# A change to a kernel

A Trainium2 kernel in raw Bass. Each change is traced through the code before it is run; then its result is given, and at the end why.

## The inputs

From the reference program:

~~~python
kernel_name = 'mk_recurrent_d2_jaxref_r8_e2d2df'
~~~

The reference program's inputs, by name, type and shape:

~~~text
L0_attn_x: float32 [2, 2048, 128]
L0_attn_Wq: float32 [128, 128]
L0_attn_bq: float32 [128]
L0_attn_Wk: float32 [128, 128]
L0_attn_bk: float32 [128]
L0_attn_Wv: float32 [128, 128]
L0_attn_bv: float32 [128]
L0_attn_Wo: float32 [128, 128]
L0_attn_bo: float32 [128]
L0_attn_rw: float32 [16, 8, 64]
L0_ffn_Wg: float32 [128, 8]
L0_ffn_W1: float32 [8, 128, 256]
L0_ffn_b1: float32 [8, 256]
L0_ffn_W2: float32 [8, 256, 128]
L0_ffn_b2: float32 [8, 128]
L1_attn_rope_cos: float32 [508, 4]
L1_attn_rope_sin: float32 [508, 4]
L1_attn_wq: float32 [128, 128]
L1_attn_wk: float32 [128, 128]
L1_attn_wv: float32 [128, 128]
L1_attn_wo: float32 [128, 128]
L1_attn_q_norm_w: float32 [8]
L1_attn_k_norm_w: float32 [8]
L1_ffn_Wg: float32 [128, 8]
L1_ffn_bg: float32 [8]
L1_ffn_W1: float32 [8, 128, 512]
L1_ffn_W2: float32 [8, 512, 128]
~~~

## The kernel

This version passes the check below. Parts that the changes do not touch are left out, as marked.

~~~python
from contextlib import ExitStack
import concourse.bass as bass
from concourse import mybir
F32 = mybir.dt.float32
BF16 = mybir.dt.bfloat16
ALU = mybir.AluOpType
ACT = mybir.ActivationFunctionType
X_AXIS = mybir.AxisListType.X
P = 128
BATCH, SEQ, D = 2, 2048, 128
TOK = BATCH * SEQ
TILES = TOK // P
CHUNK = 512
CHUNKS = TOK // CHUNK
TPC = CHUNK // P
HEADS = 16
DK = D // HEADS
PAIRS = HEADS // 2
# ... lines 19 to 22 left out
PARTS = 3
# ... lines 24 to 33 left out
HEAD_ROWS = 64
SHIFT = 32
# ... lines 36 to 38 left out
def bc(ap, shape):
    return ap.to_broadcast(shape)
def stage_semaphores(k, ctx, stage, again=False):
    nc, taken = k.nc, []
    if not again:
        return lambda name: k.whole.enter_context(nc.semaphore(stage + name))
    def clear(failed, *_):
        if failed:
            return
        with nc.Block() as block:
            @block.gpsimd
            def _(pool):
                for semaphore in taken:
                    pool.sem_clear(semaphore)
    def sem(name):
        taken.append(ctx.enter_context(nc.semaphore(stage + name)))
        return taken[-1]
    ctx.push(clear)
    return sem
def constants(k, pool):
    cleared = k.cleared
    for ap, value in k.clear:
        pool.memset(ap, value).then_inc(k.rw_cleared, 1)
    pool.memset(k.ident[:, :], 0.0).then_inc(cleared, 1)
    pool.memset(k.identb[:, :], 0.0).then_inc(cleared, 1)
    pool.memset(k.ones[:, :], 1.0)
    pool.memset(k.before[:, :], 1.0).then_inc(cleared, 1)
# ... lines 66 to 75 stand in the diff
    for m in (k.ident, k.identb):
# ... lines 77 to 88 stand in the diff
    pool.wait_ge(cleared, n + 2)
    for e in range(EXPERTS):
        pool.memset(k.weight_rank[:, e:e + 1], float(EXPERTS - e))
    k.identities_cleared = n + 2
def normalise(k, tag, Wg, wait_gate, rows=None, load=None, x_dram=None):
    nc = k.nc
    x, xnT, bank = k.x, k.xnT, k.bank
    with ExitStack() as ctx:
        sem = stage_semaphores(k, ctx, f"{tag}_")
        xc = ctx.enter_context(nc.sbuf_tensor(f"{tag}_centred", [P, TILES, D], F32))
        sq = rows if rows is not None else ctx.enter_context(nc.sbuf_tensor(f"{tag}_squares", [P, TILES, D], F32))
        st = ctx.enter_context(nc.sbuf_tensor(f"{tag}_stats", [P, 5, TILES], F32))
        total, mean, var, root, rstd = (st[:, i, :] for i in range(5))
        summed, centred, squared, varred, rooted, scaled, normed, turned, evacuated = (
            sem(n) for n in ("summed", "centred", "squared", "varred", "rooted", "scaled", "normed",
                             "turned", "evacuated"))
        block = ctx.enter_context(nc.Block())
# ... lines 106 to 109 left out
            def _(sp):
                if x_dram is not None:
                    k.load_gate(sp)
                    x_tiles = x_dram.rearrange("b (t p) d -> p (b t) d", p=P)
                    for g in range(GROUPS):
                        sp.dma_start(x[:, tiles(g), :], x_tiles[:, tiles(g), :]).then_inc(k.x_in[g], 16)
                load(sp)
        @block.vector
        def _(dve):
            def centre(g):
                if x_dram is not None:
                    dve.wait_ge(k.x_in[g], 16)
                nc.vector.tensor_reduce(total[:, tiles(g)], x[:, tiles(g), :], X_AXIS, ALU.add).then_inc(summed, 1)
                dve.wait_ge(summed, 2 * g + 1)
                nc.vector.tensor_scalar(mean[:, tiles(g)], total[:, tiles(g)], 1.0 / D, None, ALU.mult).then_inc(summed, 1)
                dve.wait_ge(summed, 2 * g + 2)
                nc.vector.tensor_tensor(xc[:, tiles(g), :], x[:, tiles(g), :],
                                        bc(mean[:, tiles(g)].unsqueeze(2), [P, GT, D]), ALU.subtract).then_inc(centred, 1)
            def variance(g):
                dve.wait_ge(squared, g + 1)
                nc.vector.tensor_reduce(total[:, tiles(g)], sq[:, tiles(g), :], X_AXIS, ALU.add).then_inc(varred, 1)
                dve.wait_ge(varred, 2 * g + 1)
                nc.vector.tensor_scalar(var[:, tiles(g)], total[:, tiles(g)], 1.0 / D, LN_EPS, ALU.mult, ALU.add).then_inc(varred, 1)
                dve.wait_ge(rooted, g + 1)
                nc.vector.reciprocal(rstd[:, tiles(g)], root[:, tiles(g)]).then_inc(scaled, 1)
# ... lines 135 to 140 left out
        def _(pool):
            if x_dram is not None:
                constants(k, pool)
            for g in range(GROUPS):
                pool.wait_ge(scaled, g + 1)
                nc.gpsimd.tensor_tensor(sq[:, tiles(g), :], xc[:, tiles(g), :],
                                        bc(rstd[:, tiles(g)].unsqueeze(2), [P, GT, D]), ALU.mult).then_inc(normed, 1)
        @block.scalar
        def _(act):
            def square(g):
                act.wait_ge(centred, g + 1)
                nc.scalar.activation(sq[:, tiles(g), :], xc[:, tiles(g), :], ACT.Square).then_inc(squared, 1)
            def evacuate(g):
                for c in (2 * g, 2 * g + 1):
                    act.wait_ge(turned, c + 1)
                    nc.scalar.activation(xnT[:, c * CHUNK:(c + 1) * CHUNK], bank[:, 1 + c % 7, :], ACT.Copy).then_inc(evacuated, 1)
            square(0)
            for g in range(GROUPS):
                if g + 1 < GROUPS:
                    square(g + 1)
                act.wait_ge(varred, 2 * g + 2)
                nc.scalar.activation(root[:, tiles(g)], var[:, tiles(g)], ACT.Sqrt).then_inc(rooted, 1)
                if g:
                    evacuate(g - 1)
            evacuate(GROUPS - 1)
        @block.tensor
        def _(pe):
            if x_dram is not None:
                pe.wait_ge(k.cleared, k.identities_cleared)
            for g in range(GROUPS):
                pe.wait_ge(normed, g + 1)
                for c in (2 * g, 2 * g + 1):
                    if c >= 7:
                        pe.wait_ge(evacuated, c - 6)
                    for t in range(TPC):
                        mm = nc.tensor.transpose(bank[:, 1 + c % 7, t * P:(t + 1) * P], sq[:, c * TPC + t, :], k.ident[:, :])
                    mm.then_inc(turned, 1)
                if g == 0:
                    wait_gate(pe)
                for c in (2 * g, 2 * g + 1):
                    pe.wait_ge(evacuated, c + 1)
                    for t in range(c * TPC, (c + 1) * TPC):
                        nc.tensor.matmul(bank[:, LOGIT, t * EXPERTS:(t + 1) * EXPERTS], xnT[:, t * P:(t + 1) * P], Wg[:, :],
                                         start=True, stop=True)
def keys_and_routing(k, w, r0, rows, sorted_dram, qT, num_w, den_w, corrections):
    nc = k.nc
    xnT, bank = k.xnT, k.bank
    with ExitStack() as ctx:
        sem = stage_semaphores(k, ctx, "kr_", again=True)
        sb = lambda name, shape, dt=F32: ctx.enter_context(nc.sbuf_tensor(f"kr_{name}", shape, dt))
# ... lines 191 to 205 left out
        at = sb("at", [P, SLOT_TILES0])
# ... lines 207 to 209 left out
            sem(n) for n in ("cleared", "q_ready", "k_ready", "v_ready", "q_out", "k_out", "v_out", "feat_ready",
                             "feat_out", "kv_done", "kv_taken", "kvT_ready", "weights_out", "sums_ready", "sums_out",
                             "stepped", "exp_ready", "exped", "hot_ready", "counted", "slot_ready"))
        scattered = k.whole.enter_context(nc.semaphore("kr_scattered"))
        block = ctx.enter_context(nc.Block())
        COUNT_BANK, P_BANK, F_BANK, KV_BANK = 0, 1, 3, 7
        U = TILES // 2
# ... lines 217 to 220 left out
        def _(sp):
            k.load_late_weights(sp)
        @block.gpsimd
        def _(pool):
            pool.memset(v[:, :, :, 2 * DK + 1:32], 0.0).then_inc(cleared, 1)
            pool.memset(v[:, :, :, 2 * DK:2 * DK + 1], 1.0).then_inc(cleared, 1)
            pool.memset(eps[:, :], EPS).then_inc(cleared, 1)
            pool.memset(num_w[:, :, :, :], 0.0).then_inc(cleared, 1)
            pool.memset(den_w[:, :, :, :], 0.0).then_inc(cleared, 1)
            pool.wait_ge(k.zeros0_stored, 16 * ZERO_STORES)
            for i in range(2):
                pool.wait_ge(slot_ready, i + 1)
                for t in range(TILES):
                    pool.indirect_dma_start(sorted_dram, bass.IndirectOffsetOnAxis(ap=r0.slot[i][:, t:t + 1], axis=0),
                                            rows[:, t, :], None).then_inc(scattered, 16)
            pool.wait_ge(scattered, 16 * 2 * TILES)
        @block.tensor
        def _(pe):
# ... lines 239 to 290 left out
            for u in range(U):
                if u % 2 == 0 and u // 2 + 1 < CHUNKS:
                    project(u // 2 + 1)
                if u == 1:
                    pe.wait_ge(hot_ready, 1)
                    flat = mask[:, :, :].rearrange("p t e -> p (t e)")
# ... lines 297 to 339 left out
        def _(dve):
# ... lines 341 to 354 left out
            def weights(b):
                dve.wait_ge(kvT_ready, b + 1)
                turned = bank[:, COUNT_BANK, 2 * b * P:(2 * b + 2) * P].rearrange("p (j s e) -> p j s e", s=2, e=32)
# ... lines 358 to 360 left out
                for s in range(2):
                    cols = slice(2 * DK * s, 2 * DK * (s + 1))
# ... lines 363 to 472 left out
def sorted_pairs_of_experts(k, WB, r0, sorted_dram, made_dram):
    nc = k.nc
    bank = k.bank
    R = 3
    HB = HIDDEN0 // P
    FROM = (0, 4, 12, 24, 36, 48, 60, 68, SLOT_TILES0)
    NG = len(FROM) - 1
    NT = SLOT_TILES0 // TPC
    TR = 3
    with ExitStack() as ctx:
        sem = stage_semaphores(k, ctx, "ep_", again=True)
        sb = lambda name, shape, dt=F32: ctx.enter_context(nc.sbuf_tensor(f"ep_{name}", shape, dt))
# ... lines 485 to 491 left out
        block = ctx.enter_context(nc.Block())
        H_BANK, Y_BANK, T_BANK = 0, 3, 6
        dram_tiles = lambda d, g: d[FROM[g] * P:FROM[g + 1] * P, :].rearrange("(j p) d -> p j d", p=P)
        group = lambda g: slots[:, FROM[g]:FROM[g + 1], :]
        W2_AT, B1_AT, B2_AT = HIDDEN0, HIDDEN0 + HB * D, HIDDEN0 + HB * D + HB
        @block.sync
        def _(sp):
            for g in range(NG):
                sp.dma_start(group(g), dram_tiles(sorted_dram, g)).then_inc(x_in[g], 16)
            for g in range(NG):
                sp.wait_ge(y_out, FROM[g + 1])
                sp.dma_start(dram_tiles(made_dram, g), group(g)).then_inc(made_stored, 16)
            sp.wait_ge(made_stored, 16 * NG)
# ... lines 505 to 543 left out
        def _(dve):
            k.wait_late(dve)
            def fetch(j):
                at = dve.value_load(r0.weight_at[0:1, j:j + 1], min_val=0, max_val=(EXPERTS - 1) * STRIDE0)
                nc.vector.tensor_copy(wt[:, j % R, :], WB[:, bass.ds(at, STRIDE0)]).then_inc(w_ready, 1)
            for j in range(R - 1):
                fetch(j)
            for j in range(SLOT_TILES0):
                if j + R - 1 < SLOT_TILES0:
                    if j:
                        dve.wait_ge(y_out, j)
                    fetch(j + R - 1)
                dve.wait_ge(y_ready, j + 1)
                dve.wait_ge(x_turned, j // TPC + 1)
                nc.vector.tensor_tensor(slots[:, j, :], bank[:, Y_BANK + j % R, 0:D], wt[:, j % R, B2_AT:B2_AT + D], ALU.add).then_inc(y_out, 1)
        @block.scalar
        def _(act):
            def take(n):
                act.wait_ge(x_turned, n + 1)
                if n >= TR:
                    act.wait_ge(h_ready, (n - TR + 1) * TPC)
                nc.scalar.activation(slotsT[:, n % TR, :], bank[:, T_BANK + n % 2, :], ACT.Copy).then_inc(xT_out, 1)
            def relu(j):
                u = j % R
                act.wait_ge(h_ready, j + 1)
                if j >= R:
                    act.wait_ge(y_ready, j - R + 1)
                for i in range(HB):
                    nc.scalar.activation(hT[:, u, i * P:(i + 1) * P], bank[:, H_BANK + u, i * P:(i + 1) * P], ACT.Relu,
                                         bias=wt[:, u, B1_AT + i:B1_AT + i + 1]).then_inc(h_out, 1)
            take(0)
            take(1)
            relu(0)
            for j in range(SLOT_TILES0):
                if j % TPC == 1 and j // TPC + 2 < NT:
                    take(j // TPC + 2)
                if j + 1 < SLOT_TILES0:
                    relu(j + 1)
def queries_and_gate(k, w, r0, made_dram, qT, num_w, den_w, corrections, y):
    nc = k.nc
    bank = k.bank
    with ExitStack() as ctx:
        sem = stage_semaphores(k, ctx, "qg_", again=True)
        sb = lambda name, shape, dt=F32: ctx.enter_context(nc.sbuf_tensor(f"qg_{name}", shape, dt))
# ... lines 588 to 591 left out
        product = sb("product", [P, 2, CHUNK])
        gathered = [k.whole.enter_context(nc.semaphore(f"qg_gathered{n}")) for n in range(CHUNKS)]
        (feat_ready, feat_out, sums_ready, den_out, inverted, out_ready, s_ready, s_out, scaled, summed, gate_ready, gated, added) = (
            sem(n) for n in ("feat_ready", "feat_out", "sums_ready", "den_out", "inverted", "out_ready", "s_ready", "s_out",
                             "scaled", "summed", "gate_ready", "gated", "added"))
        block = ctx.enter_context(nc.Block())
        F_BANK, N_BANK, D_BANK, S_BANK = 0, 4, 6, 7
        @block.gpsimd
        def _(pool):
            for t in range(TILES):
                for i in range(2):
                    pool.indirect_dma_start(y[i][:, t, :], None, made_dram,
                                            bass.IndirectOffsetOnAxis(ap=r0.slot[i][:, t:t + 1], axis=0)).then_inc(gathered[t // TPC], 16)
        @block.tensor
        def _(pe):
# ... lines 607 to 615 left out
            def sums(n, s):
# ... lines 617 to 683 left out
        def _(dve):
# ... lines 685 to 705 left out
            def add(n):
                flat = lambda a: a[:, n * TPC:(n + 1) * TPC, :].rearrange("p t d -> p (t d)")
# ... lines 708 to 720 left out
PLACES = (((0, 0), (8, 0), (16, 1), (24, 1), (48, 0), (56, 2)),
          ((0, 0), (8, 1), (16, 0), (24, 1), (48, 2), (56, 0)))
LOADS = 2 * (len(PLACES[0]) + 1), 2 * len(PLACES[1])
SLOT_GROUPS = ((0, 13), (13, 26), (26, TILES), (TILES, SLOT_TILES))
def load_rows(k, eng, U, pair, i, done):
    to = (k.queries, k.keys)[i][pair % 2]
    b, p = divmod(pair, PAIRS)
    for h in range(2):
        of = slice(2 * DK * p + DK * h, 2 * DK * p + DK * (h + 1))
        for place, part in PLACES[i]:
            at = h * HEAD_ROWS + place
            eng.dma_start(to[at:at + DK, :], U[of, i, part, b * SEQ:(b + 1) * SEQ]).then_inc(done, 16)
        if i == 0:
            at = h * HEAD_ROWS + SHIFT
            eng.dma_start(to[at:at + PARTS, :], k.zeros[0:PARTS, :].bitcast(BF16)).then_inc(done, 16)
def route_and_operands(k, w, bg, rows, r, sorted_dram, slots_of, U, V):
    nc = k.nc
    bank, xnT = k.bank, k.xnT
    TG = 2
    COLS = TG * P
    NG = TOK // COLS
    GB = SEQ // COLS
    ROPED = TPC // TG
    R = 2
    QK = 2 * D
    with ExitStack() as ctx:
        sem = stage_semaphores(k, ctx, "ro_")
        sb = lambda name, shape, dt=F32: ctx.enter_context(nc.sbuf_tensor(f"ro_{name}", shape, dt))
# ... lines 749 to 756 left out
        at = sb("at", [P, SLOT_TILES])
# ... lines 758 to 775 left out
        block = ctx.enter_context(nc.Block())
        wide = [P, TILES, EXPERTS]
        NW = TILES * EXPERTS
        SUM_BANK, COUNT_BANK = 6, 7
# ... lines 780 to 785 left out
        turns = lambda g: g % GB >= GB - ROPED
        turned_until = lambda g: g // GB * ROPED + g % GB - (GB - ROPED) + 1
        @block.sync
        def _(sp):
            sp.wait_ge(scattered, 16 * TILES)
            for i, (a, b) in enumerate(SLOT_GROUPS):
                sp.dma_start(slots_of(a, b), sorted_dram[a * P:b * P, :].rearrange("(j p) d -> p j d", p=P)).then_inc(k.slots_in[i], 16)
        @block.gpsimd
        def _(pool):
            pool.wait_ge(k.zeros_stored, 16 * 8)
            pool.wait_ge(slot_ready, 1)
            for t in range(TILES):
                pool.indirect_dma_start(sorted_dram, bass.IndirectOffsetOnAxis(ap=r.slot[:, t:t + 1], axis=0),
                                        rows[:, t, :], None).then_inc(scattered, 16)
        @block.tensor
        def _(pe):
# ... lines 802 to 831 left out
            flat = hot[:, :, :].rearrange("p t e -> p (t e)")
# ... lines 833 to 883 left out
        def _(dve):
# ... lines 885 to 951 left out
            for i in range(2):
                for odd in range(2):
                    of = bc(norm[:, i * D + odd:i * D + DK:2].unsqueeze(1), [P, TPC, DK // 2])
# ... lines 955 to 1014 left out
def sorted_experts(k, tag, W1, W2, r, made_dram, slots_of, slotsT, U):
    nc = k.nc
    bank = k.bank
    HB = r.hidden // P
    R = 3
    with ExitStack() as ctx:
        sem = stage_semaphores(k, ctx, f"{tag}_")
        sb = lambda name, shape, dt=F32: ctx.enter_context(nc.sbuf_tensor(f"{tag}_{name}", shape, dt))
# ... lines 1023 to 1028 left out
        block = ctx.enter_context(nc.Block())
# ... lines 1030 to 1037 left out
        def _(sp):
            sp.wait_ge(rows_ready, 4)
            for pair in range(2):
                for i in range(2):
                    load_rows(k, sp, U, pair, i, (k.q_loaded, k.k_loaded)[i][pair])
            for a, b in SLOT_GROUPS:
                sp.wait_ge(y_out, b)
                sp.dma_start(made_dram[a * P:b * P, :].rearrange("(j p) d -> p j d", p=P), slots_of(a, b)).then_inc(k.made_stored, 16)
            sp.wait_ge(k.made_stored, 16 * len(SLOT_GROUPS))
# ... lines 1047 to 1088 left out
        def _(pool):
            for par in range(2):
                pool.memset(k.queries[par][:, :], 0.0).then_inc(rows_cleared, 1)
                pool.memset(k.keys[par][:, :], 0.0).then_inc(rows_cleared, 1)
                pool.memset(k.values[par][:, :, :, DK + 1:32], 0.0).then_inc(rows_cleared, 1)
                pool.memset(k.values[par][:, :, :, DK:DK + 1], 1.0).then_inc(rows_cleared, 1)
            pool.wait_ge(rows_cleared, 8)
            for par in range(2):
                pool.memset(k.keys[par][SHIFT:SHIFT + PARTS, :], 1.0).then_inc(rows_ready, 1)
                pool.memset(k.keys[par][HEAD_ROWS + SHIFT:HEAD_ROWS + SHIFT + PARTS, :], 1.0).then_inc(rows_ready, 1)
        @block.vector
        def _(dve):
            dve.wait_ge(k.experts_in, 32)
            for j in range(SLOT_TILES):
                u = j % R
                at = dve.value_load(r.weight_at[0:1, j:j + 1], min_val=0, max_val=(EXPERTS - 1) * r.hidden)
                if j >= R:
                    dve.wait_ge(y_ready, j - R + 1)
                nc.vector.tensor_copy(w1[:, u, :], W1[:, bass.ds(at, r.hidden)]).then_inc(w1_ready, 1)
                nc.vector.tensor_copy(w2[:, u, :], W2[:, bass.ds(at, HB * D)]).then_inc(w2_ready, 1)
        @block.scalar
        def _(act):
            def take(n):
# ... lines 1112 to 1114 left out
                cols = len(in_turn(n)) * P
                at = n % TR * CHUNK
                nc.scalar.activation(slotsT[:, at:at + cols], bank[:, T_BANK + n % T_BANKS, 0:cols], ACT.Copy).then_inc(xT_out, 1)
# ... lines 1118 to 1122 left out
            def keep(j):
                act.wait_ge(y_ready, j + 1)
                act.wait_ge(x_turned, j // TPC + 1)
                nc.scalar.activation(slot(j), bank[:, Y_BANK + j % R, 0:D], ACT.Copy).then_inc(y_out, 1)
            take(0)
            take(1)
            relu(0)
            for j in range(SLOT_TILES):
                if j % TPC == 1 and j // TPC + 2 < NT:
                    take(j // TPC + 2)
# ... lines 1133 to 1139 stand in the diff
    QC = SEQ // CHUNK
# ... lines 1141 to 1147 stand in the diff
    R = 3
    MR = 4 // WIDE
    S_BANK, M_BANK, O_BANK = 0, 3, 7
    PR = 16
# ... lines 1152 to 1159 stand in the diff
        sb = lambda name, shape, dt=F32: ctx.enter_context(nc.sbuf_tensor(f"at_{name}", shape, dt))
        queries, keys, values = k.queries, k.keys, k.values
        probs = k.shared[:, :].rearrange("p (n t) -> p n t", n=PR)
        tops = sb("tops", [P, 2, 2 * TPC, PER_TILE])
# ... lines 1164 to 1177 stand in the diff
        keys_of = lambda s: s // G * 2 + s % 2
        maximum_of = lambda a: (1 - head_of(a), a // (2 * QC), a // G * 2 % QC + a % 2)
        head_rows = lambda h: slice(h * HEAD_ROWS, (h + 1) * HEAD_ROWS)
        unit_bank = lambda u: M_BANK + u % MR * WIDE
# ... lines 1182 to 1201 stand in the diff
            def before_copy():
                pool.sem_inc(copy_allowed, 1)
            def load(pair):
                before_copy()
                for h in range(2):
                    at = pair * 2 * DK + h * DK
                    nc.gpsimd.tensor_copy(values[pair % 2][:, :, h, 0:DK], V[:, :, at:at + DK]).then_inc(v_loaded, 1)
            def parts(m):
                pool.wait_ge(neg_ready, m + 1)
                if m:
                    pool.wait_ge(shiftT_ready, m)
                of = lambda i: shift[:, :, :].rearrange("p t (h r) -> p h t r", h=2)[:, :, :, SHIFT + i]
# ... lines 1214 to 1216 left out
                nc.gpsimd.tensor_copy(of(0), src).then_inc(shift_step, 1)
                pool.wait_ge(shift_step, 4 * m + 1)
                nc.gpsimd.tensor_tensor(rest[0], src, of(0), ALU.subtract).then_inc(shift_step, 1)
                pool.wait_ge(shift_step, 4 * m + 2)
                before_copy()
                nc.gpsimd.tensor_copy(of(1), rest[0]).then_inc(shift_step, 1)
                pool.wait_ge(shift_step, 4 * m + 3)
                nc.gpsimd.tensor_tensor(rest[1], rest[0], of(1), ALU.subtract).then_inc(shift_step, 1)
# ... lines 1225 to 1238 stand in the diff
            for n in range(NCHUNKS):
# ... lines 1240 to 1247 stand in the diff
                    load(pair + 1)
                if pair >= NPAIRS - 2:
# ... lines 1250 to 1256 stand in the diff
            def free_bank(kind, n, s=0):
                turn = turn_of[kind, n, s]
                if turn >= R:
# ... lines 1260 to 1269 stand in the diff
                if a == 0 and c == 0:
                    for i, loaded in enumerate((q_loaded, k_loaded)):
                        pe.wait_ge(loaded[pair % 2], 16 * LOADS[i] * (pair // 2 + 1))
                u = m * UNITS + a // WIDE
                if a % WIDE == 0 and u >= MR:
                    pe.wait_ge(m_out, u - MR + 1)
                rows = head_rows(h)
                at = (c * TPC + qt) * P
                mm = nc.tensor.matmul(bank[:, unit_bank(u) + a % WIDE, :], queries[pair % 2][rows, at:at + P],
                                      keys[pair % 2][rows, kb * CHUNK:(kb + 1) * CHUNK], start=True, stop=True)
                if a % WIDE == WIDE - 1:
                    mm.then_inc(m_ready, 1)
            def shifts(m):
                pe.wait_ge(shift_ready, m + 1)
                free_bank("shifts", m)
                out = bank[:, bank_of("shifts", m), :].bitcast(BF16)
                for t in range(TPC):
                    mm = nc.tensor.transpose(out[:, t * P:(t + 1) * P], shift[:, t, :], k.identb[:, :])
                mm.then_inc(shiftT_ready, 1)
            def score(n, s):
                pair, c = divmod(n, QC)
                if s == 0:
                    pe.wait_ge(shift_in, 2 * (n + 1))
                free_bank("score", n, s)
                rows = head_rows(head_of(s))
                at = keys_of(s) * P
                nc.tensor.matmul(bank[:, bank_of("score", n, s), :], keys[pair % 2][rows, at:at + P],
                                 queries[pair % 2][rows, c * CHUNK:(c + 1) * CHUNK], start=True, stop=True).then_inc(s_ready, 1)
            def weigh(n, g, half):
                pair, c = divmod(n, QC)
                if g == 0 and half == 0:
                    if c == 0:
                        pe.wait_ge(v_loaded, 2 * (pair + 1))
                    if n:
                        pe.wait_ge(sums_out, n)
                pe.wait_ge(p_ready, n * S + G * g + 3 + half)
                kt = 2 * g + half
                for j in range(4):
                    q, h = divmod(j, 2)
                    s = G * g + 2 * h + half
                    mm = nc.tensor.matmul(bank[32 * j:32 * j + 32, O_BANK, 0:HALF], values[pair % 2][:, kt, h, :],
                                          probs[:, s % PR, q * HALF:(q + 1) * HALF], start=(kt == 0), stop=(kt == NK - 1),
# ... lines 1312 to 1325 stand in the diff
                maximum(1, a)
                if a == AHEAD // 2:
                    shifts(0)
                if a >= AHEAD - FIRST_SCORES:
                    score(0, a - (AHEAD - FIRST_SCORES))
            for n in range(NCHUNKS):
                last = n == NCHUNKS - 1
                ahead = (n + 1) * S + AHEAD
                for s in range(FIRST_SCORES, S if last else S + FIRST_SCORES):
                    score(n + s // S, s % S)
                    if ahead < NCHUNKS * S:
                        maximum(*divmod(ahead, S))
# ... lines 1338 to 1345 stand in the diff
                    if s % G == 3:
                        if g == 0:
                            weigh(n, g, 0)
# ... lines 1349 to 1355 stand in the diff
                act.wait_ge(shiftT_ready, m + 1)
                pair, c = divmod(m, QC)
                for h in range(2):
                    rows = slice(h * HEAD_ROWS + SHIFT, h * HEAD_ROWS + SHIFT + PARTS)
                    nc.scalar.activation(queries[pair % 2][rows, c * CHUNK:(c + 1) * CHUNK],
                                         bank[rows, bank_of("shifts", m), 0:HALF].bitcast(BF16), ACT.Copy).then_inc(shift_in, 1)
            def exponential(n, s):
                act.wait_ge(s_ready, n * S + s + 1)
                groups = n * (S // G) + s // G + 1 - PR // G
                if s % G == 0 and groups > 0:
                    act.wait_ge(p_used, groups)
                nc.scalar.activation(probs[:, s % PR, :], bank[:, bank_of("score", n, s), :], ACT.Exp).then_inc(p_ready, 1)
# ... lines 1368 to 1401 stand in the diff
                dve.wait_ge(m_out, (m + 1) * UNITS)
                nc.vector.tensor_reduce(neg[:, :], tops[:, m % 2], X_AXIS, ALU.max, negate=True).then_inc(neg_ready, 1)
            for m in range(NCHUNKS):
                for u in range(UNITS):
                    h, qt, kb = maximum_of(u * WIDE)
                    at = unit_bank(m * UNITS + u)
                    dve.wait_ge(m_ready, m * UNITS + u + 1)
                    nc.vector.tensor_reduce(tops[:, m % 2, h * TPC + qt, kb // WIDE:kb // WIDE + 1],
                                            bank[:, at:at + WIDE, :].rearrange("p b n -> p (b n)"), X_AXIS, ALU.max).then_inc(m_out, 1)
# ... lines 1411 to 1455 stand in the diff
                if n % 2 == 0:
                    act.wait_ge(r.gathered[n * TPC // GT], 16 * GT)
# ... lines 1458 to 1480 stand in the diff
            sp.wait_ge(k.stored, 16 * NG)
def build(nc, a, out):
    with ExitStack() as whole:
        def sb(ctx, name, shape, dt=F32):
            return ctx.enter_context(nc.sbuf_tensor(name, shape, dt))
        k, w = Core(), Core()
        k.nc = nc
        k.whole = whole
        k.bank = whole.enter_context(nc.psum_tensor("bank", [P, 8, CHUNK], F32))
        k.x = sb(whole, "x", [P, TILES, D])
        k.xnT = sb(whole, "xnT", [P, TOK])
# ... lines 1492 to 1498 stand in the diff
        w.woT = sb(whole, "woT", [P, D])
        w.norm_w = sb(whole, "norm_w", [P, 2, DK])
        w.cos = sb(whole, "cos", [P, TPC, DK // 2])
        w.sin = sb(whole, "sin", [P, TPC, DK // 2])
        w.Wg1 = sb(whole, "Wg1", [P, EXPERTS])
        w.bg1 = sb(whole, "bg1", [P, EXPERTS])
        early = whole.enter_context(nc.semaphore("early_weights_in"))
        late = whole.enter_context(nc.semaphore("late_weights_in"))
        g_rows = sb(whole, "g_rows", [P, TILES, D])
        k.before = sb(whole, "before", [P, P])
        k.zeros = sb(whole, "zeros", [P, SEQ // 2])
        k.number = sb(whole, "number", [P, SLOT_TILES0])
        k.tile_start = sb(whole, "tile_start", [P, TILES])
        k.zeros_ready = whole.enter_context(nc.semaphore("zeros_ready"))
        k.gate_in = whole.enter_context(nc.semaphore("block0_gate_in"))
        k.made_stored = whole.enter_context(nc.semaphore("made_stored"))
        k.stored = whole.enter_context(nc.semaphore("out_stored"))
        k.zeros_stored = whole.enter_context(nc.semaphore("zeros_stored"))
        sorted_dram = nc.dram_tensor("sorted_tokens", (SLOTS, D), F32).ap()
        made_dram = nc.dram_tensor("made_of_sorted", (SLOTS, D), F32).ap()
        k.zeros0_stored = whole.enter_context(nc.semaphore("zeros0_stored"))
# ... lines 1520 to 1522 left out
        r.gathered = [whole.enter_context(nc.semaphore(f"gathered{g}")) for g in range(GROUPS)]
        def gather(pool, t):
# ... lines 1525 to 1574 left out
        def load_weights(sp):
            sp.wait_ge(k.rw_cleared, len(k.clear))
            for to, of in early_loads:
                sp.dma_start(to, of).then_inc(early, 16)
# ... lines 1579 to 1585 left out
        def load_late_weights(sp):
            for to, of in late_loads:
                sp.dma_start(to, of).then_inc(late, 16)
# ... lines 1589 to 1593 left out
        k.cleared = whole.enter_context(nc.semaphore("constants_cleared"))
        k.rw_cleared = whole.enter_context(nc.semaphore("weights_cleared"))
        k.x_in = [whole.enter_context(nc.semaphore(f"x_in{g}")) for g in range(GROUPS)]
        normalise(k, "ln0", Wg0, lambda pe: pe.wait_ge(k.gate_in, 16), rows=g_rows, load=k.load_weights, x_dram=a["L0_attn_x"])
        keys_and_routing(k, w, r0, g_rows, sorted0_dram, qT, num_w, den_w, corrections)
        sorted_pairs_of_experts(k, WB, r0, sorted0_dram, made0_dram)
        queries_and_gate(k, w, r0, made0_dram, qT, num_w, den_w, corrections, [g_rows, y1])
# ... lines 1601 to 1604 left out
        k.experts_in = whole.enter_context(nc.semaphore("block1_experts_in"))
# ... lines 1606 to 1608 left out
        normalise(k, "ln1", w.Wg1, k.wait_late, rows=g_rows, load=load_experts)
        U = sb(whole, "operand_parts", [P, 2, PARTS, TOK], BF16)
        V = sb(whole, "attention_values", [P, SEQ // P, BATCH * D])
        more_slots = sb(whole, "more_slots", [P, SLOT_TILES - TILES, D])
        slots_of = lambda a, b: g_rows[:, a:b, :] if b <= TILES else more_slots[:, a - TILES:b - TILES, :]
        k.slots_in = [whole.enter_context(nc.semaphore(f"slots_in{i}")) for i in range(len(SLOT_GROUPS))]
        k.q_loaded, k.k_loaded = ([whole.enter_context(nc.semaphore(f"{n}_loaded{par}")) for par in range(2)] for n in ("q", "k"))
        route_and_operands(k, w, w.bg1, g_rows, r, sorted_dram, slots_of, U, V)
        k.queries = [sb(whole, f"queries{i}", [P, SEQ], BF16) for i in range(2)]
# ... lines 1618 to 1626 stand in the diff
    import concourse.bacc as _bacc
    from concourse import mybir as _mybir
    from concourse.bass_utils import run_bass_kernel_spmd as _run
    nc = _bacc.Bacc("TRN2", target_bir_lowering=False, num_devices=1)
    arrays, args = {}, {}
    for name, a in inputs.items():
# ... lines 1633 to 1635 left out
        elif name == "L0_ffn_b1":
# ... lines 1637 to 1639 left out
        args[name] = nc.dram_tensor(f"in_{name}_dram", a.shape, _mybir.dt.from_np(a.dtype), kind="ExternalInput").ap()
    out = nc.dram_tensor("out_dram", (BATCH, SEQ, D), F32, kind="ExternalOutput").ap()
    build(nc, args, out)
    r = _run(nc, [arrays], core_ids=[0])
    return r.results[0]["out_dram"]
~~~

## The check

Each version is built for the chip and then run in the instruction-level simulator with its race detector on. The run must end, and the outputs must be finite and agree with the reference within bounds. A version can fail by a data race, a semaphore race, a deadlock, NaN or inf, wrong values, a read of memory that it has not written, or a refusal by the build. The simulator fills memory that was never written with NaN and refuses most reads of bytes that still belong to an earlier tile.

## Change 1, to the kernel above

~~~diff
--- before.py
+++ after.py
@@ -66,10 +66,9 @@
     pool.memset(k.zeros[:, :], 0.0).then_inc(k.zeros_ready, 1)
     pool.iota(k.number[:, :], [[1, SLOT_TILES0]], base=0, channel_multiplier=0, allow_small_or_imprecise_dtypes=True)
     pool.iota(k.tile_start[:, :], [[P, TILES]], base=0, channel_multiplier=0, allow_small_or_imprecise_dtypes=True)
-    pool.memset(k.sum_columns[:, :], 0.0).then_inc(cleared, 1)
     pool.memset(k.pair_mask[:, :], 0.0).then_inc(cleared, 1)
     pool.memset(k.weight_rank[:, :], 0.0).then_inc(cleared, 1)
-    n = 6
+    n = 5
     pool.wait_ge(cleared, n)
     pool.affine_select(out=k.before[:, :], in_=k.before[:, :], compare_op=ALU.is_ge, fill=0.0, base=-1,
                        pattern=[[1, P]], channel_multiplier=-1)
@@ -77,12 +76,7 @@
         pool.affine_select(out=m[:, :], in_=m[:, :], compare_op=ALU.not_equal, fill=1.0, base=0,
                            pattern=[[-1, P]], channel_multiplier=1).then_inc(cleared, 1)
     n += 2
-    for group in range(4):
-        cols = k.sum_columns[:, 9 * group:9 * group + 9]
-        pool.affine_select(out=cols, in_=cols, compare_op=ALU.not_equal, fill=1.0, base=-32 * group,
-                           pattern=[[-1, 9]], channel_multiplier=1).then_inc(cleared, 1)
-        n += 1
-        pool.wait_ge(cleared, n)
+    pool.wait_ge(cleared, n)
     pool.memset(k.pair_mask[0:FEAT, 0:DK], 1.0).then_inc(cleared, 1)
     pool.wait_ge(cleared, n + 1)
     pool.memset(k.pair_mask[FEAT:P, DK:2 * DK], 1.0).then_inc(cleared, 1)
@@ -1133,7 +1127,20 @@
                 if j + 1 < SLOT_TILES:
                     relu(j + 1)
                 keep(j)
-def softmax_attention(k, U, V, attn, gather):
+def invert_sums(k, dve, pair):
+    dve.wait_ge(k.sums_in[pair % 2], 16 * 4 * (SEQ // CHUNK) * (pair // 2 + 1))
+    if pair >= 2:
+        dve.wait_ge(k.inv_stored[pair % 2], 16 * (pair // 2))
+    k.nc.vector.reciprocal(k.inverses[:, pair % 2, :], k.sums[:, pair % 2, :]).then_inc(k.inv_ready, 1)
+def store_inverses(k, sp, inverses_dram, pair):
+    sp.wait_ge(k.inv_ready, pair + 1)
+    sp.dma_start(inverses_dram[pair].rearrange("h (a i) -> (h a) i", i=32), k.inverses[:, pair % 2, :]).then_inc(k.inv_stored[pair % 2], 16)
+def load_inverses(k, sp, inverses_dram, scale_rows, pair):
+    b, p = divmod(pair, PAIRS)
+    for h in range(2):
+        to = 2 * DK * p + DK * h
+        sp.dma_start(scale_rows[to:to + DK, b * SEQ:(b + 1) * SEQ], inverses_dram[pair, h].partition_broadcast(DK)).then_inc(k.scales_in[b], 16)
+def softmax_attention(k, U, V, attnT, scale_rows, inverses_dram, gather):
     nc = k.nc
     bank = k.bank
     NK = SEQ // P
@@ -1141,7 +1148,7 @@
     NPAIRS = BATCH * PAIRS
     NCHUNKS = NPAIRS * QC
     S = 2 * NK
-    WIDE = 1
+    WIDE = 2
     PER_TILE = QC // WIDE
     UNITS = 2 * TPC * PER_TILE
     HALF = CHUNK // 2
@@ -1152,8 +1159,8 @@
     G = 4
     AHEAD = 16
     FIRST_SCORES = G
-    SUMS_AT, SHIFTS_AT, COPY_AT = 12, 28, 4
-    NSUMS = 2 * TPC * (DK + 1)
+    SHIFTS_AT, COPY_AT = 28, 4
+    SR = 2 * QC
     GATHERED = TILES // (2 * QC)
     with ExitStack() as ctx:
         sem = stage_semaphores(k, ctx, "at_")
@@ -1164,14 +1171,13 @@
         neg = sb("neg", [P, 2 * TPC])
         left = sb("left", [P, 2, 2 * TPC])
         shift = sb("shift", [P, TPC, P], BF16)
-        sumsT = sb("sumsT", [P, 2, HALF])
-        inv = sb("inv", [P, 2, QC * 2 * TPC])
-        sums_rows = sb("sums_rows", [P, 2, QC * NSUMS])
+        sumsT = sb("sumsT", [P, SR, HALF])
         (cleared, copy_allowed, v_loaded, m_ready, m_out, neg_ready, shift_step, shift_ready, shiftT_ready, shift_in, s_ready,
-         p_ready, p_used, sums_out, turned, sums_read, inv_ready, attn_out) = (
+         p_ready, p_used, sums_out) = (
             sem(n) for n in ("cleared", "copy_allowed", "v_loaded", "m_ready", "m_out", "neg_ready", "shift_step", "shift_ready",
-                             "shiftT_ready", "shift_in", "s_ready", "p_ready", "p_used", "sums_out", "turned", "sums_read", "inv_ready",
-                             "attn_out"))
+                             "shiftT_ready", "shift_in", "s_ready", "p_ready", "p_used", "sums_out"))
+        attn_in, sums_in, inv_ready = k.attn_in, k.sums_in, k.inv_ready
+        attn_until = lambda n: 16 * 4 * (n % (NCHUNKS // BATCH) // 2 + 1)
         q_loaded, k_loaded = k.q_loaded, k.k_loaded
         block = ctx.enter_context(nc.Block())
         head_of = lambda s: s // 2 % 2
@@ -1182,20 +1188,43 @@
         turns = [("shifts", 0, 0)]
         for n in range(NCHUNKS):
             for s in range(S):
-                if s == SUMS_AT and n:
-                    turns.append(("sums", n - 1, 0))
                 if s == SHIFTS_AT and n + 1 < NCHUNKS:
                     turns.append(("shifts", n + 1, 0))
                 turns.append(("score", n, s))
-        turns.append(("sums", NCHUNKS - 1, 0))
         turn_of = {of: i for i, of in enumerate(turns)}
         bank_of = lambda kind, n, s=0: S_BANK + turn_of[kind, n, s] % R
         @block.sync
         def _(sp):
-            for pair in range(2, NPAIRS):
-                sp.wait_ge(p_used, (pair - 1) * QC * S // G)
-                load_rows(k, sp, U, pair, 0, q_loaded[pair % 2])
-                load_rows(k, sp, U, pair, 1, k_loaded[pair % 2])
+            def place_sums(n):
+                pair, c = divmod(n, QC)
+                b, p = divmod(pair, PAIRS)
+                sp.wait_ge(sums_out, n + 1)
+                if pair >= 2 and c == 0:
+                    sp.wait_ge(inv_ready, pair - 1)
+                for j in range(4):
+                    q, h = divmod(j, 2)
+                    to = 2 * DK * p + DK * h
+                    at = b * SEQ + c * CHUNK + q * HALF
+                    sp.dma_start(attnT[to:to + DK, at:at + HALF], sumsT[32 * j:32 * j + DK, n % SR, :]).then_inc(attn_in[b][n % 2], 16)
+                    rows = h * HEAD_ROWS + (2 * c + q) * 8
+                    sp.dma_start(k.sums[rows:rows + 8, pair % 2, :],
+                                 sumsT[32 * j + DK:32 * j + DK + 1, n % SR, :].rearrange("o (a i) -> o a i", a=8)).then_inc(sums_in[pair % 2], 16)
+            for n in range(NCHUNKS):
+                pair, c = divmod(n, QC)
+                if c == 0 and 1 <= pair < NPAIRS - 1:
+                    sp.wait_ge(p_used, n * S // G)
+                    load_rows(k, sp, U, pair + 1, 0, q_loaded[(pair + 1) % 2])
+                    load_rows(k, sp, U, pair + 1, 1, k_loaded[(pair + 1) % 2])
+                place_sums(n)
+                if c == 2 and pair:
+                    store_inverses(k, sp, inverses_dram, pair - 1)
+                if n == (NPAIRS - 1) * QC:
+                    for par in range(2):
+                        sp.wait_ge(q_loaded[par], 16 * LOADS[0] * NPAIRS // 2)
+                        sp.wait_ge(k_loaded[par], 16 * LOADS[1] * NPAIRS // 2)
+                        sp.wait_ge(k.inv_stored[par], 16 * (NPAIRS // 2 - 1))
+                    for done in range(NPAIRS - 2):
+                        load_inverses(k, sp, inverses_dram, scale_rows, done)
         @block.gpsimd
         def _(pool):
             pool.memset(shift[:, :, :], 0.0).then_inc(cleared, 1)
@@ -1225,14 +1254,6 @@
                 pool.wait_ge(shift_step, 4 * m + 4)
                 before_copy()
                 nc.gpsimd.tensor_copy(of(2), rest[1]).then_inc(shift_ready, 1)
-            def normalise_sums(pair):
-                pool.wait_ge(sums_read, QC * (pair + 1))
-                pool.wait_ge(inv_ready, pair + 1)
-                of = sums_rows[:, pair % 2, :].rearrange("p (t h e) -> p t h e", h=2, e=DK + 1)
-                to = attn[:, :, pair * 2 * DK:(pair + 1) * 2 * DK]
-                nc.gpsimd.tensor_tensor(to.rearrange("p t (h e) -> p t h e", h=2), of[:, :, :, 0:DK],
-                                        bc(inv[:, pair % 2, :].rearrange("p (t h) -> p t h", h=2).unsqueeze(3), [P, NK, 2, DK]),
-                                        ALU.mult).then_inc(attn_out, 1)
             pool.wait_ge(cleared, 1)
             load(0)
             parts(0)
@@ -1240,8 +1261,6 @@
                 pair, c = divmod(n, QC)
                 if n + 1 < NCHUNKS:
                     parts(n + 1)
-                if c == 1 and pair:
-                    normalise_sums(pair - 1)
                 if c == 0 and pair + 1 < NPAIRS:
                     if pair:
                         pool.wait_ge(p_used, n * S // G)
@@ -1250,7 +1269,12 @@
                     first = (n - (NPAIRS - 2) * QC) * GATHERED
                     for t in range(first, first + GATHERED):
                         gather(pool, t)
-            normalise_sums(pair)
+            for par in range(2):
+                pool.wait_ge(attn_in[0][par], 16 * 4 * PAIRS * QC // 2)
+            pool.wait_ge(k.scales_in[0], 16 * 2 * PAIRS)
+            for c in range(QC):
+                of = slice(c * CHUNK, (c + 1) * CHUNK)
+                nc.gpsimd.tensor_tensor(attnT[:, of], attnT[:, of], scale_rows[:, of], ALU.mult).then_inc(k.attn_scaled, 1)
         @block.tensor
         def _(pe):
             pe.wait_ge(cleared, 1)
@@ -1260,10 +1284,8 @@
                     before, m, t = turns[turn - R]
                     if before == "score":
                         pe.wait_ge(p_ready, m * S + t + 1)
-                    elif before == "shifts":
+                    else:
                         pe.wait_ge(shift_in, 2 * (m + 1))
-                    else:
-                        pe.wait_ge(sums_read, m + 1)
             def maximum(m, a):
                 pair, c = divmod(m, QC)
                 h, qt, kb = maximum_of(a)
@@ -1312,14 +1334,6 @@
                                           tile_position=(0, 32 * j), skip_group_check=True)
                 if half == 1:
                     mm.then_inc(p_used, 1)
-            def transposed_sums(n):
-                pe.wait_ge(sums_out, n + 1)
-                free_bank("sums", n)
-                out = bank[:, bank_of("sums", n), 0:NSUMS].rearrange("p (q t e) -> p q t e", q=2, t=2)
-                for t in range(2):
-                    mm = nc.tensor.matmul(out[:, :, t, :], sumsT[:, n % 2, t * P:(t + 1) * P],
-                                          k.sum_columns[:, :].rearrange("p (q e) -> p q e", q=2), start=True, stop=True)
-                mm.then_inc(turned, 1)
             for a in range(S):
                 maximum(0, a)
             for a in range(AHEAD):
@@ -1338,8 +1352,6 @@
                         ahead += 1
                     if s == SHIFTS_AT - 1 and not last:
                         shifts(n + 1)
-                    if s == SUMS_AT - 1 and n:
-                        transposed_sums(n - 1)
                     g = s // G - 1
                     if s % G == 1 and g:
                         weigh(n, g, 0)
@@ -1349,7 +1361,6 @@
                         weigh(n, g, 1)
             for half in range(2):
                 weigh(n, S // G - 1, half)
-            transposed_sums(n)
         @block.scalar
         def _(act):
             def take_shifts(m):
@@ -1368,34 +1379,21 @@
             def take_sums(n):
                 act.wait_ge(p_used, (n + 1) * (S // G))
                 if n >= 2:
-                    act.wait_ge(turned, n - 1)
-                nc.scalar.activation(sumsT[:, n % 2, :], bank[:, O_BANK, 0:HALF], ACT.Copy).then_inc(sums_out, 1)
-            def read_sums(n):
-                act.wait_ge(turned, n + 1)
-                pair, c = divmod(n, QC)
-                if c == 0 and pair >= 2:
-                    act.wait_ge(attn_out, pair - 1)
-                nc.scalar.activation(sums_rows[:, pair % 2, c * NSUMS:(c + 1) * NSUMS], bank[:, bank_of("sums", n), 0:NSUMS], ACT.Copy).then_inc(sums_read, 1)
+                    act.wait_ge(attn_in[(n - 2) // (NCHUNKS // BATCH)][n % 2], attn_until(n - 2))
+                if n >= SR:
+                    act.wait_ge(inv_ready, (n - SR) // QC + 1)
+                nc.scalar.activation(sumsT[:, n % SR, :], bank[:, O_BANK, 0:HALF], ACT.Copy).then_inc(sums_out, 1)
             take_shifts(0)
             for n in range(NCHUNKS):
                 for s in range(S):
                     exponential(n, s)
                     if s == COPY_AT - 1 and n:
                         take_sums(n - 1)
-                    if s == SUMS_AT - 1 and n:
-                        read_sums(n - 1)
                     if s == SHIFTS_AT - 1 and n + 1 < NCHUNKS:
                         take_shifts(n + 1)
             take_sums(n)
-            read_sums(n)
         @block.vector
         def _(dve):
-            def invert(pair):
-                dve.wait_ge(sums_read, QC * (pair + 1))
-                if pair >= 2:
-                    dve.wait_ge(attn_out, pair - 1)
-                of = sums_rows[:, pair % 2, :].rearrange("p (t h e) -> p t h e", h=2, e=DK + 1)
-                nc.vector.reciprocal(inv[:, pair % 2, :].rearrange("p (t h) -> p t h", h=2), of[:, :, :, DK]).then_inc(inv_ready, 1)
             def negate(m):
                 if m:
                     dve.wait_ge(shift_ready, m)
@@ -1411,45 +1409,39 @@
                     if u == 0 and m:
                         negate(m - 1)
                     if u == 1 and m >= 3 + QC and (m - 3) % QC == 0:
-                        invert((m - 3) // QC - 1)
+                        invert_sums(k, dve, (m - 3) // QC - 1)
             negate(m)
-            for pair in range(NPAIRS - 1, NPAIRS):
-                invert(pair)
-def finish(k, w, attn, g_rows, r, out_dram):
+def finish(k, w, attnT, scale_rows, inverses_dram, g_rows, r, out_dram):
     nc = k.nc
     bank = k.bank
     GB = SEQ // CHUNK
     NG = BATCH * GB
-    R = 4
+    NPAIRS = BATCH * PAIRS
+    R = 8
     with ExitStack() as ctx:
         sem = stage_semaphores(k, ctx, "fin_")
         sb = lambda name, shape: ctx.enter_context(nc.sbuf_tensor(f"fin_{name}", shape, F32))
-        attnT = sb("attnT", [P, R, CHUNK])
-        product = sb("product", [P, R, CHUNK])
-        g_ready, turned, taken, projected, gated, added = (
-            sem(n) for n in ("g_ready", "turned", "taken", "projected", "gated", "added"))
+        product = sb("product", [P, 4, CHUNK])
+        g_ready, projected, gated, added = (sem(n) for n in ("g_ready", "projected", "gated", "added"))
         block = ctx.enter_context(nc.Block())
         out_tiles = out_dram.rearrange("b (t p) d -> p (b t) d", p=P)
         tiles = lambda n: range(n * TPC, (n + 1) * TPC)
         @block.tensor
         def _(pe):
-            for n in range(NG + 1):
-                if n < NG:
-                    if n >= R:
-                        pe.wait_ge(taken, n - R + 1)
-                    b, c = divmod(n, GB)
-                    for t in range(TPC):
-                        mm = nc.tensor.transpose(bank[:, n % R, t * P:(t + 1) * P], attn[:, c * TPC + t, b * D:(b + 1) * D], k.ident[:, :])
-                    mm.then_inc(turned, 1)
-                if n:
-                    m = n - 1
-                    pe.wait_ge(taken, m + 1)
-                    if m >= R:
-                        pe.wait_ge(gated, m - R + 1)
-                    for t in range(TPC):
-                        mm = nc.tensor.matmul(bank[:, R + m % R, t * P:(t + 1) * P], attnT[:, m % R, t * P:(t + 1) * P], w.woT[:, :],
-                                              start=True, stop=True)
-                    mm.then_inc(projected, 1)
+            for n in range(NG):
+                pe.wait_ge(k.attn_scaled, n + 1)
+                for t in range(TPC):
+                    at = n * CHUNK + t * P
+                    mm = nc.tensor.matmul(bank[:, n % R, t * P:(t + 1) * P], attnT[:, at:at + P], w.woT[:, :], start=True, stop=True)
+                mm.then_inc(projected, 1)
+        @block.gpsimd
+        def _(pool):
+            for par in range(2):
+                pool.wait_ge(k.attn_in[1][par], 16 * 4 * PAIRS * GB // 2)
+            pool.wait_ge(k.scales_in[1], 16 * 2 * PAIRS)
+            for n in range(GB, NG):
+                of = slice(n * CHUNK, (n + 1) * CHUNK)
+                nc.gpsimd.tensor_tensor(attnT[:, of], attnT[:, of], scale_rows[:, of], ALU.mult).then_inc(k.attn_scaled, 1)
         @block.scalar
         def _(act):
             for n in range(NG):
@@ -1458,23 +1450,26 @@
                 for t in tiles(n):
                     ins = nc.scalar.activation(g_rows[:, t, :], g_rows[:, t, :], ACT.Silu, scale=r.gate[:, t:t + 1])
                 ins.then_inc(g_ready, 1)
-                act.wait_ge(turned, n + 1)
-                if n >= R:
-                    act.wait_ge(projected, n - R + 1)
-                nc.scalar.activation(attnT[:, n % R, :], bank[:, n % R, :], ACT.Copy).then_inc(taken, 1)
         @block.vector
         def _(dve):
             flat = lambda a, n: a[:, n * TPC:(n + 1) * TPC, :].rearrange("p t d -> p (t d)")
             for n in range(NG):
+                if n == 1:
+                    invert_sums(k, dve, NPAIRS - 1)
                 dve.wait_ge(projected, n + 1)
                 dve.wait_ge(g_ready, n + 1)
-                if n >= R:
-                    dve.wait_ge(added, n - R + 1)
-                nc.vector.tensor_tensor(product[:, n % R, :], bank[:, R + n % R, :], flat(g_rows, n), ALU.mult).then_inc(gated, 1)
+                if n >= 4:
+                    dve.wait_ge(added, n - 3)
+                nc.vector.tensor_tensor(product[:, n % 4, :], bank[:, n % R, :], flat(g_rows, n), ALU.mult).then_inc(gated, 1)
                 dve.wait_ge(gated, n + 1)
-                nc.vector.tensor_tensor(flat(k.x, n), flat(k.x, n), product[:, n % R, :], ALU.add).then_inc(added, 1)
+                nc.vector.tensor_tensor(flat(k.x, n), flat(k.x, n), product[:, n % 4, :], ALU.add).then_inc(added, 1)
         @block.sync
         def _(sp):
+            store_inverses(k, sp, inverses_dram, NPAIRS - 1)
+            for par in range(2):
+                sp.wait_ge(k.inv_stored[par], 16 * NPAIRS // 2)
+            for pair in range(NPAIRS - 2, NPAIRS):
+                load_inverses(k, sp, inverses_dram, scale_rows, pair)
             for n in range(NG):
                 sp.wait_ge(added, n + 1)
                 sp.dma_start(out_tiles[:, n * TPC:(n + 1) * TPC, :], k.x[:, n * TPC:(n + 1) * TPC, :]).then_inc(k.stored, 16)
@@ -1492,7 +1487,6 @@
         k.ident = sb(whole, "ident", [P, P])
         k.identb = sb(whole, "identb", [P, P], BF16)
         k.ones = sb(whole, "ones", [P, P])
-        k.sum_columns = sb(whole, "sum_columns", [P, 36])
         k.pair_mask = sb(whole, "pair_mask", [P, 2 * DK])
         k.weight_rank = sb(whole, "weight_rank", [P, EXPERTS])
         w.wqkv = sb(whole, "wqkv", [P, 3 * D])
@@ -1618,9 +1612,17 @@
         k.keys = [sb(whole, f"keys{i}", [P, SEQ], BF16) for i in range(2)]
         k.values = [sb(whole, f"values{i}", [P, SEQ // P, 2, 32]) for i in range(2)]
         sorted_experts(k, "ffn1", W11, W21, r, made_dram, slots_of, k.xnT, U)
-        attn = k.xnT[:, :].rearrange("p (t n) -> p t n", n=BATCH * D)
-        softmax_attention(k, U, V, attn, gather)
-        finish(k, w, attn, g_rows, r, out)
+        scale_rows = U[:, 0, 0:2, :].rearrange("p a t -> p (a t)").bitcast(F32)
+        inverses_dram = nc.dram_tensor("inverses_of_sums", (BATCH * PAIRS, 2, SEQ), F32).ap()
+        k.sums = sb(whole, "sums", [P, 2, 32])
+        k.inverses = sb(whole, "inverses", [P, 2, 32])
+        k.attn_in = [[whole.enter_context(nc.semaphore(f"attn_in{b}{par}")) for par in range(2)] for b in range(BATCH)]
+        k.sums_in, k.inv_stored, k.scales_in = ([whole.enter_context(nc.semaphore(f"{n}{par}")) for par in range(2)]
+                                                for n in ("sums_in", "inv_stored", "scales_in"))
+        k.inv_ready = whole.enter_context(nc.semaphore("inv_ready"))
+        k.attn_scaled = whole.enter_context(nc.semaphore("attn_scaled"))
+        softmax_attention(k, U, V, k.xnT, scale_rows, inverses_dram, gather)
+        finish(k, w, k.xnT, scale_rows, inverses_dram, g_rows, r, out)
 _TURNED = {"L1_attn_wq": "L1_attn_wqT", "L1_attn_wk": "L1_attn_wkT", "L1_attn_wv": "L1_attn_wvT", "L1_attn_wo": "L1_attn_woT"}
 def kernel(**inputs):
     import numpy as _np
~~~

### Trace

1. The hunks, in order.
- `constants`: drops `k.sum_columns`; counts on `cleared` change.
- New `invert_sums`, `store_inverses`, `load_inverses`: `k.sums`, `k.inverses`, DRAM `inverses_dram`, `scale_rows`; semaphores `sums_in`, `inv_ready`, `inv_stored`, `scales_in`.
- `softmax_attention`: `WIDE` 1 to 2 (banks 3 to 6), `sumsT` becomes an 8-slot ring, `inv` and `sums_rows` go, "sums" turns go.
- SP: `place_sums`, moved `load_rows`, inverse stores and loads.
- Pool: `normalise_sums` gone, scaling of half the columns of `attnT`. PE: `transposed_sums` gone. ACT: `read_sums` gone, new waits. DVE: `invert_sums`.
- `finish`: PE reads `attnT` directly, `R = 8`, `product` has 4 slots, Pool scales the rest, DVE inverts pair 15.
- `build`: `scale_rows` over `U`, new persistent tensors and semaphores.

2. Do the constant counts add up? Increments before `pool.wait_ge(cleared, n)`: ident, identb, before, pair_mask, weight_rank, which is 5. Two identity selects give 7, awaited; the two pair_mask memsets give 8 and 9. `identities_cleared = n + 2` is 9. Closed.

3. `WIDE = 2`: MR = 2, PER_TILE = 2, UNITS = 16. Unit 0 is a = 0, 1: one head, qt 0, kb 0 and 1, banks 3 and 4. Unit 1 (a = 2, 3) uses banks 5 and 6. Unit 2 reuses 3 and 4 after `m_out >= 1`. a = 4, 5 give kb 2 and 3, so `kb // WIDE` is 1. The last unit, a = 30, 31, has qt 3, kb 2 and 3. `tops` is [P, 2, 8, 2] and every column is written. The DVE read spans two banks; the Trainium skill (Advanced Engine Details) says one instruction may read several PSUM banks. O_BANK 7 is not touched.

4. Turns: PE issues score 27, shifts(n+1), score 28, and the list holds the same order. Only two kinds are left, so `else` is shifts. `shifts(n + 1)` at s = 27 needs `negate(n+1)`, which DVE runs after m = n+2, u = 0. PE is then at maximum (n+2)*32 + 8, already past a = 1. No cycle.

5. `place_sums(0)`: j = 0..3 gives q, h; attention rows 32j..32j+7 go to features `16p + 8h`, columns `b*2048 + c*512 + q*256`. Row 32j+8 holds the sum, since `values[..., DK]` is 1.0. Destination rows `64h + (2c+q)*8`; the last is 64 + 56 + 8 = 128, so all partitions of `k.sums` are written. The source has one partition and walks later dims within it, as the partition rule requires. Source [1, 8, 32] and destination [8, 32] have 256 elements each; the printed lines do not show whether the builder minds the extra dim.

6. Counts. `sums_in` gets 16*4 per chunk, 256 per pair, and pair 15 waits 2048 after eight odd pairs. `place_sums(8)` waits `inv_ready >= 1` before writing the pair-0 slot again. DVE inverts pair 0 at m = 7, pair 14 at m = 63. `store_inverses(0)` is at n = 6; PE reaches m = 7, u = 1 near n = 5, s = 22, with sums of chunk 3 taken at n = 4, s = 3. No deadlock. At n = 60, stores 0 to 13 have been issued: seven per parity, 112, the awaited value. Store 14 comes at n = 62.

7. Could `scale_rows` overwrite `U` while it is read? It covers `U[:, 0, 0:2, :]`, 16384 bytes, 4096 fp32. At n = 60 SP waits 16*14*8 and 16*12*8, all loads of all pairs. The last `load_rows` was at n = 56. Closed by `sp.wait_ge(q_loaded[par], ...)` and its k twin. DRAM reads of the inverses follow `inv_stored`.

8. The `sumsT` ring inside the stage: chunk 8 reuses slot 0. ACT waits `attn_in` for chunk 6, which cumulatively covers chunk 0, and `inv_ready >= 1`, which implies the sums DMAs of pair 0. Chunk 63 waits `attn_in[1][1] >= 960`, covering chunk 61, and `inv_ready >= 14`. Within the stage the ring holds.

9. Scaling: Pool waits 1024 on each `attn_in[0][par]` (16 chunks of 64) and 256 on `scales_in[0]` (8 pairs, 2 DMAs). In `finish`, Pool waits the same for batch 1, with pairs 14 and 15 loaded by SP. `attn_scaled` reaches 4, then 8; PE waits n + 1. `NG` = 8 outputs use banks 0 to 7 once each. DVE inverts pair 15 at n = 1, before anything that depends on it; no cycle.

10. What happens to `sumsT` when its stage closes? `at_` tensors end with the stage, and `fin_product` is allocated next with no persistent tensor in between. Before the change, `sumsT` was read only by PE, never by a DMA. Now SP issues DMAs from it, and the `softmax_attention` SP block ends after `place_sums(63)` with no final wait. Offsets in the freed area, by allocation order: `tops` 0 to 128, `neg` to 160, `left` to 224, `shift` to 1248, `sumsT` 1248 to 9440. `fin_product` is 4*2048 = 8192 bytes from offset 0, if freed space is reused from its start.

11. Is each slot's last DMA awaited before DVE writes `product`?
- n = 0, bytes 0 to 2048: slot 0, chunk 56. `attn_in` was covered by `take_sums(58)`, sums by `invert_sums(14)`.
- n = 1 and n = 2, to 6144: slots 0 to 4, chunks 56 to 60. Chunk 60's attention DMAs are covered by `take_sums(62)`, its sums by `invert_sums(15)` at n = 1.
- n = 3, bytes 6144 to 8192: slots 4, 5, and slot 6, which starts at 1248 + 6*1024 = 7392. Slot 6 holds chunk 62.

12. Chunk 62's attention DMAs increment `attn_in[1][0]`. ACT's last such waits are for chunks 60 and 61. Full `attn_in[1]` is awaited only by Pool in `finish`, and its first result reaches DVE through `projected >= 5` at n = 4. DVE at n = 3 waits `projected >= 4`, fed by Pool's batch-0 work, and `g_ready`. DVE did wait for all `sums_in[1]`, a later DMA on the same queue, but the Trainium skill (DMA: Bandwidth & Descriptors) says completion is not FIFO per issuing engine, and data has landed only at the DMA's own full count. So the read of `sumsT[32*j:32*j + DK, 6, :]` and the write of `product[:, 3, :]` share bytes 7392 to 8192 with nothing ordering them. Whether leaving a `Block` also drains DMAs is not printed; other stages close with explicit waits such as `sp.wait_ge(made_stored, 16 * NG)`.

13. Remaining places. Attention-stage space grows by about 4 KiB (`sumsT` +6144, `sums_rows` and `inv` -2560, smaller items), while `finish` shrinks; the total cannot be formed. Finish's other accesses: `product` slot 0 at n = 4 waits `added >= 1`; `flat(k.x, n)` is stored after `added`.

14. Arithmetic, counts and progress hold. The one open access is the DMA read of `sumsT` slot 6 outliving its stage against DVE's `product` write at n = 3. It depends on stack reuse of the freed space and on a block exit not waiting for DMAs. The forecast is a data race, with a pass as the alternative.

Verdict before the run: it fails with a data race (chance of passing: 46 in 100).

### Result

The version passed the check. It also gave the right result on a Trainium2 chip.

## Why change 1 passed

A near version failed with a data race:

~~~text
RaceCondition: Single-core race (core 0)
READ(inverses) without proper synchronization with prior op WRITE(inverses) which is DVE instruction #1793, but this READ is only synchronized with DVE instructions through #1792. The current op is SDMA packets on HWDGE queue of SP (qSPDynamicHW) engines 0,1,2,3,4,5,6,7,8,9,10,11,12,13,14,15 (#1057 on engine 0).
Prior Instruction I-30235 : DVE Reciprocal wait:S[inv_stored0]>=112 out=[dt.float32@inverses_set:[[64, 128], [1, 32]]] in=[dt.float32@sums_set:[[64, 128], [1, 32]]]  update:S[inv_ready]++1
[cut]
~~~

From that version to this one:

~~~diff
--- before.py
+++ after.py
@@ -1412,5 +1412,4 @@
                         invert_sums(k, dve, (m - 3) // QC - 1)
             negate(m)
-            invert_sums(k, dve, NPAIRS - 2)
 def finish(k, w, attnT, scale_rows, inverses_dram, g_rows, r, out_dram):
     nc = k.nc
@@ -1467,5 +1466,4 @@
         @block.sync
         def _(sp):
-            store_inverses(k, sp, inverses_dram, NPAIRS - 2)
             store_inverses(k, sp, inverses_dram, NPAIRS - 1)
             for par in range(2):
~~~

The tightest place is the two-slot `inverses` buffer, whose store is gated only by a count. `store_inverses` waits `inv_ready, pair + 1`, which counts the right reciprocal if each pair is inverted exactly once, in order. The DVE loop calls `invert_sums(k, dve, (m - 3) // QC - 1)` at m = 7, 11, ..., 63, giving pairs 0 to 14. `finish` adds pair 15 at `if n == 1:`. That makes sixteen increments, and the number p + 1 always belongs to pair p.

The near version inverted pair 14 again after `negate(m)` and stored it again in `finish`. The message's writer waits `inv_stored0>=112`, which is 16 * 7, hence pair 14. The repeated reciprocal is the 16th increment, while the pair-14 store at n = 62 waits only for 15, so its read of slot 0 is not ordered behind that write, nor is that write, which waits only for 112, ordered behind the read. The read is likely the first pair-14 store, at n = 62. SP has by then waited `sums_out` 63, which follows `negate(63)`, the DVE instruction just before the repeat, and nothing there covers the repeat itself. The message does not say which store it is. The duplicate would also have met the wait for 16 of the pair-15 store (not run).

The rule, from the code and the message: a counted wait covers only the increments up to its value.

The `sumsT` reuse also holds by the Trainium skill (DMA: Bandwidth & Descriptors). Attention and sums DMAs both have slowest dims of 8, so both use the lowest 8 engines. In one ring a later packet's write, a semaphore write included, comes after every earlier packet's read, and DVE awaits all of `sums_in[1]` at n = 1.

The trace in hindsight. Step 12 went wrong. It took "completion is not FIFO per issuing engine" as general and concluded "nothing ordering them". The page's counterexample is a later DMA on fewer engines than the earlier one. Here `attnT[to:to + DK, at:at + HALF]` and `k.sums[rows:rows + 8, pair % 2, :]`, with their sources, both give k = 8 on the same engines. The wait for 2048 on `sums_in[1]` includes chunk 63's sums DMAs, issued after chunk 62's attention DMAs, so those had read `sumsT` before `product[:, 3, :]` was written. The printed shapes and that page showed it. That the simulator credits exactly this ordering is likely, not shown.

Step 6 did place the pair-14 inversion at m = 63, and step 9 that of pair 15, but neither stated that the sixteen increments match the sixteen pairs one to one, which is what the near version broke. Step 4 is off by one: after score 27 the last maximum issued is (n+2)*32 + 7; its conclusion stands.

To carry over. When a counted semaphore gates a two-slot buffer across two stages, list every producer call and check that increment p + 1 comes from item p. Before calling a DMA read unordered, compare its engine count with that of later awaited DMAs on the same queue.
